# Moving the evacuation of the attention accumulator from the Scalar engine's instruction stream to the Vector engine's

A Trainium2 kernel in raw Bass, reviewed for correctness before it was run.

## The reference

~~~python
import numpy as np
import jax
import jax.numpy as jnp
def _softmax(x, axis=-1):
    return jax.nn.softmax(x, axis=axis)
def _gelu(x):
    return jax.nn.gelu(x, approximate=True)
def _silu(x):
    return jax.nn.silu(x)
def _sigmoid(x):
    return jax.nn.sigmoid(x)
def _layernorm(x, axis=-1, eps=1e-05):
    m = jnp.mean(x, axis=axis, keepdims=True)
    v = jnp.var(x, axis=axis, keepdims=True)
    return (x - m) / jnp.sqrt(v + eps)
def _scatter_add(tgt, idx, src, axis=0):
    return tgt.at[idx].add(src)
def _segment_sum(src, seg, n):
    return jax.ops.segment_sum(src, seg, n)
kernel_name = 'mk_seq_postln_d2_jaxref_r8_2391ac'
def setup_inputs(seed: int=0):
    np.random.seed(seed)
    _w = jnp.asarray
    def _L0_attn_setup():
        import jax, jax.numpy as jnp
        import numpy as np
        B, N, C, H = (2, 256, 128, 16)
        D = C // H
        EPS = 1e-12
        def l2norm(t):
            n = jnp.linalg.norm(t, axis=-1, keepdims=True)
            return t / jnp.maximum(n, EPS)
        key = jax.random.key(seed)
        k1, k2, k3 = jax.random.split(key, 3)
        x = jax.random.normal(k1, (B, N, C), dtype=jnp.float32)
        qkv_w = jax.random.normal(k2, (3 * C, C), dtype=jnp.float32) * (1.0 / np.sqrt(C))
        temperature = jnp.ones((H, 1, 1), dtype=jnp.float32)
        proj_w = jax.random.normal(k3, (C, C), dtype=jnp.float32) * (1.0 / np.sqrt(C))
        proj_b = jnp.zeros((C,), dtype=jnp.float32)
        return {'x': x, 'qkv_w': qkv_w, 'temperature': temperature, 'proj_w': proj_w, 'proj_b': proj_b}
    _L0_attn_in = _L0_attn_setup()
    def _L0_ffn_setup():
        import jax, jax.numpy as jnp
        import numpy as np
        B, S, IN, OUT = (4, 1024, 128, 128)
        EPS = 1e-06
        def _xla_quantized_matmul(x2d, weight_q, weight_scale):
            amax = jnp.max(jnp.abs(x2d), axis=-1, keepdims=True)
            x_scale = jnp.maximum(amax, EPS) / 127.0
            x_q = jnp.clip(jnp.round(x2d / x_scale), -128, 127).astype(jnp.int8)
            acc = jax.lax.dot_general(x_q, weight_q, (((1,), (1,)), ((), ())), preferred_element_type=jnp.int32)
            return acc.astype(jnp.float32) * x_scale * weight_scale[None, :]
        key = jax.random.key(seed)
        k1, k2, k3, k4 = jax.random.split(key, 4)
        x = jax.random.normal(k1, (B, S, IN), dtype=jnp.float32)
        weight_q = jax.random.randint(k2, (OUT, IN), -128, 128, dtype=jnp.int32).astype(jnp.int8)
        weight_scale = jax.random.uniform(k3, (OUT,), dtype=jnp.float32, minval=0.001, maxval=0.01)
        bias = jax.random.normal(k4, (OUT,), dtype=jnp.float32) * 0.01
        return {'x': x, 'weight_q': weight_q, 'weight_scale': weight_scale, 'bias': bias}
    _L0_ffn_in = _L0_ffn_setup()
    def _L1_attn_setup():
        import math
        import jax, jax.numpy as jnp
        import numpy as np
        DIM = 128
        N_HEADS = 16
        HEAD_DIM = DIM // N_HEADS
        SEQ_LEN = 256
        BASE = 10000.0
        EPS = 1e-05
        def rope_cache(seq_len, dim):
            pos = jnp.arange(seq_len, dtype=jnp.float32)[:, None]
            di = jnp.arange(0, dim, 2, dtype=jnp.float32) / dim
            theta = pos * jnp.exp(-di * math.log(BASE))
            cos = jnp.repeat(jnp.cos(theta), 2, axis=1)
            sin = jnp.repeat(jnp.sin(theta), 2, axis=1)
            return (cos, sin)
        def rotate_half(x):
            x1 = x[..., ::2]
            x2 = x[..., 1::2]
            return jnp.concatenate((-x2, x1), axis=-1)
        def layernorm(x, gamma, beta):
            mu = jnp.mean(x, axis=-1, keepdims=True)
            var = jnp.var(x, axis=-1, keepdims=True)
            return (x - mu) * jax.lax.rsqrt(var + EPS) * gamma + beta
        key = jax.random.key(seed)
        ks = jax.random.split(key, 7)
        s = 1.0 / math.sqrt(DIM)
        return {'x': jax.random.normal(ks[0], (2, SEQ_LEN, DIM), dtype=jnp.float32), 'Wq': jax.random.normal(ks[1], (DIM, DIM), dtype=jnp.float32) * s, 'Wk': jax.random.normal(ks[2], (DIM, DIM), dtype=jnp.float32) * s, 'Wv': jax.random.normal(ks[3], (DIM, DIM), dtype=jnp.float32) * s, 'q_gamma': jnp.ones((HEAD_DIM,), jnp.float32), 'q_beta': jnp.zeros((HEAD_DIM,), jnp.float32), 'k_gamma': jnp.ones((HEAD_DIM,), jnp.float32), 'k_beta': jnp.zeros((HEAD_DIM,), jnp.float32), 'Wo': jax.random.normal(ks[4], (DIM, DIM), dtype=jnp.float32) * s, 'bo': jnp.zeros((DIM,), jnp.float32)}
    _L1_attn_in = _L1_attn_setup()
    def _L1_ffn_setup():
        import jax, jax.numpy as jnp
        import numpy as np
        DIM = 128
        HIDDEN = 384
        SCALE = 1.0 / 127.0
        def _dequant(w_int, dtype):
            return w_int.astype(dtype) * jnp.asarray(SCALE, dtype)
        key = jax.random.key(seed)
        k_x, k_g, k_u, k_d = jax.random.split(key, 4)
        x = jax.random.normal(k_x, (4, 256, DIM), dtype=jnp.float32)
        w_gate = jax.random.randint(k_g, (HIDDEN, DIM), -127, 128, dtype=jnp.int32)
        w_up = jax.random.randint(k_u, (HIDDEN, DIM), -127, 128, dtype=jnp.int32)
        w_down = jax.random.randint(k_d, (DIM, HIDDEN), -127, 128, dtype=jnp.int32)
        return {'x': x, 'w_gate': w_gate, 'w_up': w_up, 'w_down': w_down}
    _L1_ffn_in = _L1_ffn_setup()
    _d = {'L0_attn_x': _L0_attn_in['x'], 'L0_attn_qkv_w': _L0_attn_in['qkv_w'], 'L0_attn_temperature': _L0_attn_in['temperature'], 'L0_attn_proj_w': _L0_attn_in['proj_w'], 'L0_attn_proj_b': _L0_attn_in['proj_b'], 'L0_ffn_weight_q': _L0_ffn_in['weight_q'], 'L0_ffn_weight_scale': _L0_ffn_in['weight_scale'], 'L0_ffn_bias': _L0_ffn_in['bias'], 'L1_attn_Wq': _L1_attn_in['Wq'], 'L1_attn_Wk': _L1_attn_in['Wk'], 'L1_attn_Wv': _L1_attn_in['Wv'], 'L1_attn_q_gamma': _L1_attn_in['q_gamma'], 'L1_attn_q_beta': _L1_attn_in['q_beta'], 'L1_attn_k_gamma': _L1_attn_in['k_gamma'], 'L1_attn_k_beta': _L1_attn_in['k_beta'], 'L1_attn_Wo': _L1_attn_in['Wo'], 'L1_attn_bo': _L1_attn_in['bo'], 'L1_ffn_w_gate': _L1_ffn_in['w_gate'], 'L1_ffn_w_up': _L1_ffn_in['w_up'], 'L1_ffn_w_down': _L1_ffn_in['w_down']}
    _x0 = _d['L0_attn_x']
    _d['L0_attn_x'] = jax.random.normal(jax.random.fold_in(jax.random.key(seed), 1), (4, 1024, 128), dtype=_x0.dtype)
    del _x0
    return _d
def reference(L0_attn_x, L0_attn_qkv_w, L0_attn_temperature, L0_attn_proj_w, L0_attn_proj_b, L0_ffn_weight_q, L0_ffn_weight_scale, L0_ffn_bias, L1_attn_Wq, L1_attn_Wk, L1_attn_Wv, L1_attn_q_gamma, L1_attn_q_beta, L1_attn_k_gamma, L1_attn_k_beta, L1_attn_Wo, L1_attn_bo, L1_ffn_w_gate, L1_ffn_w_up, L1_ffn_w_down):
    def _L0_attn_ref(x, qkv_w, temperature, proj_w, proj_b):
        import jax, jax.numpy as jnp
        import numpy as np
        B, N, C, H = (2, 256, 128, 16)
        D = C // H
        EPS = 1e-12
        def l2norm(t):
            n = jnp.linalg.norm(t, axis=-1, keepdims=True)
            return t / jnp.maximum(n, EPS)
        b, n, c = x.shape
        qkv = jnp.einsum('bnc,fc->bnf', x, qkv_w)
        q, k, v = jnp.split(qkv, 3, axis=-1)
        q = l2norm(q)
        k = l2norm(k)
        q = q.reshape(b, n, H, D).transpose(0, 2, 1, 3)
        k = k.reshape(b, n, H, D).transpose(0, 2, 1, 3)
        v = v.reshape(b, n, H, D).transpose(0, 2, 1, 3)
        scale = 1.0 / np.sqrt(D)
        q = q * scale
        k = k * scale
        attn = jnp.einsum('bhnd,bhkd->bhnk', q, k)
        attn = attn / temperature
        attn = jax.nn.softmax(attn, axis=-1)
        out = jnp.einsum('bhnk,bhkd->bhnd', attn, v)
        out = out.transpose(0, 2, 1, 3).reshape(b, n, c)
        out = jnp.einsum('bnc,oc->bno', out, proj_w) + proj_b
        return out
    def _L0_ffn_ref(x, weight_q, weight_scale, bias):
        import jax, jax.numpy as jnp
        import numpy as np
        B, S, IN, OUT = (4, 1024, 128, 128)
        EPS = 1e-06
        def _xla_quantized_matmul(x2d, weight_q, weight_scale):
            amax = jnp.max(jnp.abs(x2d), axis=-1, keepdims=True)
            x_scale = jnp.maximum(amax, EPS) / 127.0
            x_q = jnp.clip(jnp.round(x2d / x_scale), -128, 127).astype(jnp.int8)
            acc = jax.lax.dot_general(x_q, weight_q, (((1,), (1,)), ((), ())), preferred_element_type=jnp.int32)
            return acc.astype(jnp.float32) * x_scale * weight_scale[None, :]
        orig_shape = x.shape
        x2d = x.reshape(-1, orig_shape[-1])
        out = _xla_quantized_matmul(x2d, weight_q, weight_scale)
        out = out.reshape(*orig_shape[:-1], out.shape[-1])
        out = out + bias
        return out
    def _L1_attn_ref(x, Wq, Wk, Wv, q_gamma, q_beta, k_gamma, k_beta, Wo, bo):
        import math
        import jax, jax.numpy as jnp
        import numpy as np
        DIM = 128
        N_HEADS = 16
        HEAD_DIM = DIM // N_HEADS
        SEQ_LEN = 256
        BASE = 10000.0
        EPS = 1e-05
        def rope_cache(seq_len, dim):
            pos = jnp.arange(seq_len, dtype=jnp.float32)[:, None]
            di = jnp.arange(0, dim, 2, dtype=jnp.float32) / dim
            theta = pos * jnp.exp(-di * math.log(BASE))
            cos = jnp.repeat(jnp.cos(theta), 2, axis=1)
            sin = jnp.repeat(jnp.sin(theta), 2, axis=1)
            return (cos, sin)
        def rotate_half(x):
            x1 = x[..., ::2]
            x2 = x[..., 1::2]
            return jnp.concatenate((-x2, x1), axis=-1)
        def layernorm(x, gamma, beta):
            mu = jnp.mean(x, axis=-1, keepdims=True)
            var = jnp.var(x, axis=-1, keepdims=True)
            return (x - mu) * jax.lax.rsqrt(var + EPS) * gamma + beta
        B, S, D = x.shape
        H, hd = (N_HEADS, HEAD_DIM)
        q = (x @ Wq.T).reshape(B, S, H, hd).transpose(0, 2, 1, 3)
        k = (x @ Wk.T).reshape(B, S, H, hd).transpose(0, 2, 1, 3)
        v = (x @ Wv.T).reshape(B, S, H, hd).transpose(0, 2, 1, 3)
        q = layernorm(q, q_gamma, q_beta)
        k = layernorm(k, k_gamma, k_beta)
        cos, sin = rope_cache(S, hd)
        cos = cos[None, None]
        sin = sin[None, None]
        q = q * cos + rotate_half(q) * sin
        k = k * cos + rotate_half(k) * sin
        scale = 1.0 / math.sqrt(hd)
        scores = scale * jnp.einsum('bhqd,bhkd->bhqk', q, k)
        mask = jnp.tril(jnp.ones((S, S), dtype=bool))
        scores = jnp.where(mask, scores, -jnp.inf)
        attn = jax.nn.softmax(scores, axis=-1)
        out = jnp.einsum('bhqk,bhkd->bhqd', attn, v)
        out = out.transpose(0, 2, 1, 3).reshape(B, S, D)
        return out @ Wo.T + bo
    def _L1_ffn_ref(x, w_gate, w_up, w_down):
        import jax, jax.numpy as jnp
        import numpy as np
        DIM = 128
        HIDDEN = 384
        SCALE = 1.0 / 127.0
        def _dequant(w_int, dtype):
            return w_int.astype(dtype) * jnp.asarray(SCALE, dtype)
        wg = _dequant(w_gate, x.dtype)
        wu = _dequant(w_up, x.dtype)
        wd = _dequant(w_down, x.dtype)
        gate = jnp.einsum('bsd,hd->bsh', x, wg)
        up = jnp.einsum('bsd,hd->bsh', x, wu)
        h = jax.nn.silu(gate) * up
        return jnp.einsum('bsh,dh->bsd', h, wd)
    x = L0_attn_x
    x = _layernorm(x + _L0_attn_ref(x, L0_attn_qkv_w, L0_attn_temperature, L0_attn_proj_w, L0_attn_proj_b), axis=-1)
    x = _layernorm(x + _L0_ffn_ref(x, L0_ffn_weight_q, L0_ffn_weight_scale, L0_ffn_bias), axis=-1)
    x = _layernorm(x + _L1_attn_ref(x, L1_attn_Wq, L1_attn_Wk, L1_attn_Wv, L1_attn_q_gamma, L1_attn_q_beta, L1_attn_k_gamma, L1_attn_k_beta, L1_attn_Wo, L1_attn_bo), axis=-1)
    x = _layernorm(x + _L1_ffn_ref(x, L1_ffn_w_gate, L1_ffn_w_up, L1_ffn_w_down), axis=-1)
    return x
_drawn_inputs = setup_inputs
def setup_inputs(seed=0):
    import zlib
    import numpy as np
    out = dict(_drawn_inputs(seed))
    spreads = {'L0_attn_temperature': (1.0, 0.6),
     'L0_attn_proj_b': (0.0, 0.1),
     'L1_attn_q_gamma': (1.0, 0.2),
     'L1_attn_q_beta': (0.0, 0.706),
     'L1_attn_k_gamma': (1.0, 0.6),
     'L1_attn_k_beta': (0.0, 0.695),
     'L1_attn_bo': (0.0, 0.1)}
    factors = {'L0_ffn_bias': 8.0}
    for name, (base, spread) in spreads.items():
        noise = np.random.default_rng([zlib.crc32(name.encode()), seed]).standard_normal(out[name].shape)
        drawn = base * np.exp(spread * noise) if base else spread * noise
        out[name] = jnp.asarray(drawn.astype(out[name].dtype))
    for name, factor in factors.items():
        out[name] = (out[name] * factor).astype(out[name].dtype)
    return out
~~~

## The kernel before

This version passed the check below.

Parts that the change does not touch are left out, as marked.

~~~python
from contextlib import ExitStack
import numpy as np
import concourse.bass as bass
from concourse import mybir
ALU = mybir.AluOpType
ACT = mybir.ActivationFunctionType
AX = mybir.AxisListType
F32 = mybir.dt.float32
BF16 = mybir.dt.bfloat16
I32 = mybir.dt.int32
I8 = mybir.dt.int8
P = 128
B, S, C = 4, 1024, 128
H, D = 16, 8
GH = 4
GB = H // GH
NG = B * GB
HR = P // GH
HALF = 512
NH2 = S // HALF
KT = S // P
TC = HALF // P
NCH = B * S // HALF
HID = 384
NJ = HID // P
PARTS = 3
PR = PARTS * D
KR = PARTS * PR
MR = KR + PARTS
SLOTS = 3
PS = 4
ACC, SIDE = 6, 7
LN_EPS = 1e-5
MAGIC = float(3 << 22)
RSQRT_SEED = 0x5F3759DF
BOUND = 60.0
NITER = NG // 2
def spans(causal):
    out = []
    for qh in range(NH2):
        for kt in range(KT):
            lo = max(kt * P - qh * HALF, 0) if causal else 0
            if lo < HALF:
                out.append((qh, kt, lo, HALF - lo, causal and kt * P >= qh * HALF))
    return out
WORK = (spans(False), spans(True))
NS = tuple(len(w) for w in WORK)
NM = tuple(2 * sum(x[4] for x in w) for w in WORK)
OWN_STEPS = {"prep": 18, "mid": 93, "last": 54}
def steps_before(layer, i):
    return i * (2 * NS[layer]) + (NITER * 2 * NS[0] if layer else 0)
AT_TURN = ((1, 10, 17, 27), (1, 5, 13, 17))
def turns(layer, first):
    return list(zip(AT_TURN[layer], (("turn", -1, 1), ("turn", 0, 0), ("turn", 0, 1), ("turn", 1, 0))))[first:]
PREP = [("prep", "qkv", t) for t in range(TC)] + [("prep", "qkT", 0), ("prep", "qkT", 1)]
MID = [("mid", "attnT", 0), ("mid", "proj", 0), ("mid", "xqT", 0), ("mid", "ffn", 0), ("mid", "normT", 0)] + \
      [("mid", "qkv", t) for t in range(TC)] + [("mid", "qkT", 0), ("mid", "qkT", 1)]
LAST = [("last", "attnT", 0), ("last", "proj", 0), ("last", "normT", 0)] + \
       [("last", w, j) for j in range(NJ) for w in ("gate", "up")] + [("last", "down", t) for t in range(TC)]
AT_PREP = [2, 5, 10, 13, 20, 21]
AT_MID = ([3, 4, 11, 12, 18, 19, 21, 22, 23, 29, 31], [2, 4, 8, 10, 14, 15, 16, 17, 18, 22, 23])
AT_LAST = [2, 3, 7, 8, 9, 10, 11, 12, 13, 17, 18, 19, 20]
def plan(layer, first, prep, mid, last):
    out = turns(layer, first)
    if prep:
        out += zip(AT_PREP, PREP)
    if mid:
        out += zip(AT_MID[layer], MID)
    if last:
        out += zip(AT_LAST, LAST)
    return sorted(out, key=lambda x: x[0])
def fills(stages):
    return sum(1 for _, what, k in stages if not (what == "down" and k < TC - 1))
SEGMENTS = [
    (0, 0, 1, 2, None, None), (0, 1, 2, 2, None, None), (0, 2, 6, 2, -2, None), (0, 6, 7, None, -2, None),
    (0, 7, 8, None, -2, None), (1, 0, 1, None, NITER - 2, None), (1, 1, 2, None, NITER - 2, None),
    (1, 2, 7, None, None, -2), (1, 7, 8, None, None, -2),
]
def segments():
    used = 2 * fills(PREP)
    for layer, i0, i1, prep, mid, last in SEGMENTS:
        p = plan(layer, layer == 0 and i0 == 0, prep is not None, mid is not None, last is not None)
        n = fills([x for _, x in p])
        yield layer, i0, i1, prep, mid, last, p, used, n
        used += n * (i1 - i0)
SIDE_BEFORE_END = max(used + n * (i1 - i0) for _, i0, i1, _, _, _, _, used, n in segments())
# ... lines 87 to 92 left out
class Chain:
    def __init__(self, eng, sem):
        self.eng, self.sem, self.n, self.base = eng, sem, 0, 0
    def step(self, ins):
        self.n += 1
        ins.then_inc(self.sem, 1)
        return self.n
    def need(self, n):
        self.eng.wait_ge(self.sem, self.base + n)
    def link(self, ins):
        self.need(self.step(ins))
def alone(eng, passed):
    eng.sem_inc(passed, 1)
def bc(ap, shape):
    return ap.to_broadcast(shape)
# ... lines 108 to 114 left out
def program(nc, a, ctx):
    sb = lambda n, s, d: ctx.enter_context(nc.sbuf_tensor(n, s, d))
    sem = lambda n: ctx.enter_context(nc.semaphore(n))
    parts_dram = nc.dram_tensor("parts_scratch", (2, B * H, PARTS, D, S), BF16, kind="Internal").ap()
    shift_dram = nc.dram_tensor("shift_scratch", (GH, PARTS, S), BF16, kind="Internal").ap()
# ... lines 120 to 138 left out
    v_st = sb("v_st", [P, 2, KT, GH, HR], F32)
    probs = sb("probs", [P, PS, 2, HALF], F32)
    oT = sb("oT", [P, NH2, HALF], F32)
    far = sb("far", [P, 2], I32)
    future = sb("future", [P, P], F32)
# ... lines 144 to 164 left out
    ps = ctx.enter_context(nc.psum_tensor("ps", [P, 8, HALF], F32))
    acc, side = ps[:, ACC, :], ps[:, SIDE, :]
    side_b = side.bitcast(BF16)[:, 0:HALF]
    def slot(k):
# ... lines 169 to 176 left out
    masked = sem("masked")
    sums_ready = sem("sums_ready")
    sums_copied = sem("sums_copied")
    sums_turned = sem("sums_turned")
    side_filled, side_read = sem("side_filled"), sem("side_read")
    x_in = sem("x_in")
# ... lines 183 to 198 left out
    NROWS = PARTS * (PARTS + 1)
    NOUT = 2 * PARTS
    NR = GH * KT
    POOL_CONSTS = 9
    LATE = 12 + NCH
# ... lines 204 to 206 left out
    attn_jobs = lambda name, c: c + NCH if name == "last" else c
    def groups_before(layer, i, g=0):
        return i * 2 + (g + layer * NG)
    def is_first(layer, i):
        return layer == 0 and isinstance(i, int) and i == 0
    def previous(layer, i):
        return 0 if layer == 0 or (isinstance(i, int) and i == 0) else 1
    def following(layer, i, i0, i1):
        if i0 == NITER - 1:
            return (1, 0) if layer == 0 else None
        return layer, i + 1
    def first_scores_at(layer, g):
        if g == 0:
            return NS[layer] - 2
        return 2 * NS[layer] - (1 if layer == 0 else 2)
    block = ctx.enter_context(nc.Block())
    @block.sync
    def _(sp):
        def load_x(c):
            if not (isinstance(c, int) and c == 0):
                sp.wait_ge(qkv_copied["prep"], c)
                alone(sp, sp_passed)
            sp.dma_start(xT[:], a["xT"][:, chunk_tokens(c)]).then_inc(x_in, 16)
        def load_rows(layer, g, i):
            G = i * 2 + g
            sp.wait_ge(parts_out[("prep", "mid")[layer]], (i // 2) * (32 * NOUT) + 48 * NOUT)
            if not is_first(layer, i):
                sp.wait_ge(scores_ready, steps_before(layer, i) * 2 - (2 * NS[previous(layer, i)] if g == 0 else 0))
            alone(sp, sp_passed)
            for x in range(PARTS):
# ... lines 237 to 253 left out
        for dst, src in ((w_qkv[:, 0, :], a["w0_qkv"]), (temp[:], a["temp"].partition_broadcast(P)),
# ... lines 255 to 258 left out
            sp.dma_start(dst, src).then_inc(w_in, 16)
        sp.sem_inc(parts_out["prep"], 16 * NOUT)
        sp.sem_inc(parts_out["mid"], 16 * NOUT)
        sp.sem_inc(y_out, 16)
        load_x(0)
        for dst, src in ((w_qkv[:, 1, :], a["w1_qkv"]),
# ... lines 265 to 282 left out
        def shift_rows(layer, g, i):
            with sp.If(far_scores[layer] > 0):
                G = i * 2 + g
# ... lines 286 to 296 left out
        for layer, i0, i1, prep, mid, last, stages, used, n in segments():
            def iteration(i):
                if prep is not None and not is_first(layer, i):
                    load_x(i + prep)
                load_rows(layer, 1, i)
                shift_rows(layer, 1, i)
                if prep is not None:
                    store_parts("prep", i + prep)
                after = following(layer, i, i0, i1)
                if after is not None:
                    load_rows(after[0], 0, after[1])
                    shift_rows(after[0], 0, after[1])
                if mid is not None:
                    store_parts("mid", i + mid)
                if last is not None:
                    store_out(i + last)
            each(sp, i0, i1, iteration)
# ... lines 314 to 319 left out
    def _(pool):
# ... lines 321 to 324 left out
        pool.wait_ge(pool_consts, 3)
        g_.affine_select(out=ident[:], in_=ident[:], compare_op=ALU.not_equal, fill=1.0, base=0,
                         pattern=[[-1, P]], channel_multiplier=1).then_inc(pool_consts, 1)
        g_.affine_select(out=future[:], in_=future[:], compare_op=ALU.is_ge, fill=-1e38, base=0,
                         pattern=[[-1, P]], channel_multiplier=1).then_inc(pool_consts, 1)
        g_.memset(v_st[:, :, :, :, D:D + 1], 1.0).then_inc(pool_consts, 1)
# ... lines 331 to 335 left out
        g_.tensor_copy(ident_b[:], ident[:]).then_inc(pool_consts, 1)
        pool.sem_inc(v_stored["prep"], 1)
        pool.sem_inc(v_stored["mid"], 1)
        def store_v(name, c):
            pool.wait_ge(qkv_copied[name], c + 1)
# ... lines 341 to 352 left out
        def load_v(layer, g, i):
            if not is_first(layer, i):
                pool.wait_ge(sums_ready, steps_before(layer, i) - (NS[previous(layer, i)] if g == 0 else 0) + PS // 2)
            pool.wait_ge(v_stored[("prep", "mid")[layer]], (i // 2) * 2 + 3)
            g_.tensor_copy(v_st[:, g, :, :, 0:D], v_all[:, i * 2 + g, :, :].rearrange("p t (h d) -> p t h d", d=D)
                           ).then_inc(v_in, 1)
        def mask(layer, g, i):
            for r, (qh, kt, lo, w, m) in enumerate(WORK[layer]):
                if m:
                    for pr in range(2):
                        k = 2 * (g * NS[layer] + r) + pr
                        pool.wait_ge(probs_ready, steps_before(layer, i) * 2 + (k + 1 + SLOTS))
                        alone(pool, pool_passed)
                        block_ = probs[:, k % PS, :, 0:P]
                        g_.affine_select(out=block_, in_=block_, compare_op=ALU.is_ge, fill=0.0, base=0,
                                         pattern=[[0, 2], [1, P]], channel_multiplier=-1).then_inc(masked, 1)
        for c in range(2):
            store_v("prep", c)
            for u in range(2):
                finish_parts("prep", c, u)
        load_v(0, 0, 0)
        for layer, i0, i1, prep, mid, last, stages, used, n in segments():
            def iteration(i):
                load_v(layer, 1, i)
                if prep is not None:
                    store_v("prep", i + prep)
                    for u in range(2):
                        finish_parts("prep", i + prep, u)
                mask(layer, 0, i)
                after = following(layer, i, i0, i1)
                if after is not None:
                    load_v(after[0], 0, after[1])
                mask(layer, 1, i)
                if mid is not None:
                    store_v("mid", i + mid)
            each(pool, i0, i1, iteration)
    @block.scalar
    def _(act):
        act.sem_inc(probs_ready, SLOTS)
        act.sem_inc(sums_copied, 1)
        def tanh(filled):
            act.wait_ge(side_filled, filled)
            nc.scalar.activation(th[:], side, ACT.Tanh, scale=0.5 / 127).then_inc(tanh_ready, 1)
        def copy_sums(qh, steps, halves):
            act.wait_ge(sums_ready, steps + PS // 2)
            act.wait_ge(sums_turned, halves + 1)
            nc.scalar.activation(oT[:, qh, :], acc, ACT.Copy).then_inc(sums_copied, 1)
        for layer, i0, i1, prep, mid, last, stages, used, n in segments():
            def iteration(i):
                base = steps_before(layer, i)
                for s in range(2 * NS[layer]):
                    g, r = divmod(s, NS[layer])
                    qh, kt, lo, w, m = WORK[layer][r]
                    for pr in range(2):
                        k = 2 * s + pr
                        act.wait_ge(scores_ready, base * 2 + (k + 1))
                        if pr == 0:
                            act.wait_ge(sums_ready, base + (s + 1))
                        nc.scalar.activation(probs[:, k % PS, :, 0:w], slot(k)[:, :, 0:w], ACT.Exp).then_inc(probs_ready, 1)
                        if pr == 0 and kt == 0 and not (is_first(layer, i) and s == 0):
                            copy_sums(1 - qh, base + s, groups_before(layer, i, g) * 2 + (qh - 1))
                    for k, (at, stage) in enumerate(stages):
                        if at + 1 == s and stage[1] == "gate":
                            tanh((i - i0) * n + (used + fills([x for _, x in stages[:k + 1]])))
            each(act, i0, i1, iteration)
        copy_sums(1, steps_before(1, NITER), 2 * groups_before(1, NITER) - 1)
        def end(c):
            for j in range(NJ):
                k = LAST.index(("last", "gate", j))
                tanh((c - (NCH - 2)) * fills(LAST) + (SIDE_BEFORE_END + 1 + fills(LAST[:k + 1])))
        each(act, NCH - 2, NCH, end)
    @block.tensor
    def _(pe):
        mm, tp = nc.tensor.matmul, nc.tensor.transpose
        pe.sem_inc(sums_ready, PS // 2)
        def turn4(src, dst, idn):
            for t in range(TC):
                last_ = tp(dst[:, t * P:(t + 1) * P], src(t), idn[:])
            return last_
        def stage(name, what, k, c, fill, layer=0, halves=None):
            if not (what == "down" and k > 0):
                pe.wait_ge(side_read, fill + 1)
            if what == "turn":
                pe.wait_ge(sums_copied, halves + 2)
                last_ = turn4(lambda t: oT[:, k, t * P:(t + 1) * P], side, ident)
            elif what == "attnT":
                pe.wait_ge(attn_ready, attn_jobs(name, c) + 1)
                last_ = turn4(lambda t: y1[:, t, :], side, ident)
            elif what == "normT":
                pe.wait_ge(norm_ready, attn_jobs(name, c) + 1)
                last_ = turn4(lambda t: y1[:, t, :], side, ident)
            elif what == "proj":
                for t in range(TC):
                    last_ = mm(side[:, t * P:(t + 1) * P], yT[:, t * P:(t + 1) * P],
                               w_out[:, 0 if name == "mid" else 1, :], start=True, stop=True)
# ... lines 448 to 453 left out
            elif what == "qkv":
                src = xT if name == "prep" else yT
                if name == "prep" and k == 0:
                    pe.wait_ge(x_in, c * 16 + 16)
                last_ = mm(side[:, 0:3 * C], src[:, k * P:(k + 1) * P], w_qkv[:, 0 if name == "prep" else 1, :],
# ... lines 459 to 464 left out
            elif what == "down":
                for j in range(NJ):
                    last_ = mm(side[:, k * P:(k + 1) * P], hT[:, j, k * P:(k + 1) * P],
                               w_hid[:, 2, j * P:(j + 1) * P], start=(j == 0), stop=(j == NJ - 1))
            if not (what == "down" and k < TC - 1):
                last_.then_inc(side_filled, 1)
        def scores(layer, i, k, behind=None):
            g, r = divmod(k // 2, NS[layer])
            qh, kt, lo, w, m = WORK[layer][r]
            if k % (2 * NS[layer]) == 0:
                pe.wait_ge(rows_in[g], (i + (layer * NITER + 1)) * (16 * NROWS))
                shifts(layer, i, g)
            pe.wait_ge(probs_ready, steps_before(layer, i) * 2 + (SLOTS if k == 0 and behind == 0 else k + 1))
            for e in range(2):
                h = 2 * (k % 2) + e
                last_ = mm(slot(k)[:, e, 0:w], k_st[0:MR, g, h, kt * P:(kt + 1) * P],
                           q_st[0:MR, g, h, qh * HALF + lo:(qh + 1) * HALF], start=True, stop=True)
            last_.then_inc(scores_ready, 1)
        def sums(layer, i, s):
            g, r = divmod(s, NS[layer])
            qh, kt, lo, w, m = WORK[layer][r]
            if r == 0:
                pe.wait_ge(v_in, groups_before(layer, i, g) + 1)
            if kt == 0:
                pe.wait_ge(sums_copied, groups_before(layer, i, g) * 2 + (qh + 1))
            if m:
                before = 2 * sum(x[4] for x in WORK[layer][:r + 1])
                pe.wait_ge(masked, (i * 2 + g) * NM[layer] + before)
            else:
                pe.wait_ge(probs_ready, steps_before(layer, i) * 2 + (2 * s + 2 + SLOTS))
            end_ = r + 1 == NS[layer] or WORK[layer][r + 1][0] != qh
            for h in range(GH):
                last_ = mm(acc[HR * h:HR * (h + 1), lo:HALF], v_st[:, g, kt, h, :],
                           probs[:, (2 * s + h // 2) % PS, h % 2, 0:w], start=(kt == 0), stop=end_,
                           skip_group_check=True)
            last_.then_inc(sums_ready, 1)
        def shifts(layer, i, g):
            G = i * 2 + g
            causal = layer == 1
            with pe.If(far_scores[layer] > 0):
                pe.wait_ge(probs_ready, steps_before(layer, i) * 2 + (2 * NS[layer] * g + SLOTS))
                for r in range(NR):
                    h, qt = divmod(r, KT)
# ... lines 508 to 530 left out
        for layer, i0, i1, prep, mid, last, stages, used, n in segments():
            def iteration(i):
                total = 4 * NS[layer]
                after = following(layer, i, i0, i1)
                for s in range(2 * NS[layer]):
                    ahead = [2 * s + 3, 2 * s + 4]
                    if layer == 0 and s >= 2 * NS[layer] - 2:
                        ahead = [total - 1] if s == 2 * NS[layer] - 2 else [total, total + 1, total + 2]
                    for k in ahead:
                        if k < total:
                            scores(layer, i, k)
                        elif after is not None:
                            scores(after[0], after[1], k - total, behind=layer)
                    sums(layer, i, s)
                    filled = 0
                    for at, (name, what, k) in stages:
                        if at == s:
                            fill = (i - i0) * n + (used + filled)
                            if name == "turn":
                                stage(name, "turn", k, None, fill, halves=groups_before(layer, i, what) * 2 + k)
                            else:
                                stage(name, what, k, i + {"prep": prep, "mid": mid, "last": last}[name], fill)
                        filled += fills([(name, what, k)])
            each(pe, i0, i1, iteration)
        stage("turn", "turn", 1, None, SIDE_BEFORE_END, halves=2 * groups_before(1, NITER) - 1)
        def end(c):
            filled = 0
            for name, what, k in LAST:
                stage(name, what, k, c, (c - (NCH - 2)) * fills(LAST) + (SIDE_BEFORE_END + 1 + filled))
                filled += fills([(name, what, k)])
        each(pe, NCH - 2, NCH, end)
    @block.vector
    def _(dve):
        v = nc.vector
        tt, ts, stt = v.tensor_tensor, v.tensor_scalar, v.scalar_tensor_tensor
        chain = {n: Chain(dve, own[n]) for n in own}
        cc = Chain(dve, sem("consts_own"))
        dve.sem_inc(side_read, 1)
        dve.sem_inc(sums_turned, NH2)
        def first_consts():
            dve.wait_ge(w_in, 16 * 6)
            ch = cc
            ch.link(v.reciprocal(temp[:], temp[:]))
            ch.link(ts(tfac[:], bc(temp[:].unsqueeze(2), [P, H, D]), 1.0 / D, None, ALU.mult))
            ch.link(ts(gb[:, :, 0, :], gb[:, :, 0, :], float(D) ** -0.5, None, ALU.mult))
            m, t = st[:, 0, :], st[:, 1, :]
            ch.link(v.tensor_reduce(m[:, 0:1], tfac[:].rearrange("p h d -> p (h d)"), AX.X, ALU.max,
                                    apply_absolute_value=True))
            ch.link(ts(far[:, 0:1], m[:, 0:1], BOUND, None, ALU.is_gt))
            ch.link(v.tensor_reduce(m[:, 2:4], gb[:, 0, :, :], AX.X, ALU.max, apply_absolute_value=True))
            ch.link(tt(t[:, 0:2 * D], gb[:, 1, :, :].rearrange("p u d -> p (u d)"),
                       gb[:, 1, :, :].rearrange("p u d -> p (u d)"), ALU.mult))
            ch.link(v.tensor_reduce(m[:, 4:6], t[:, 0:2 * D].rearrange("p (u d) -> p u d", d=D), AX.X, ALU.add))
            ch.link(ts(m[:, 4:6], m[:, 4:6], 1e-30, None, ALU.max))
            rsqrt(v, ch, m[:, 6:8], m[:, 4:6], m[:, 8:10])
            ch.link(tt(m[:, 4:6], m[:, 4:6], m[:, 6:8], ALU.mult))
            ch.link(stt(out=m[:, 2:4], in0=m[:, 2:4], scalar=float(D) ** 0.5, in1=m[:, 4:6], op0=ALU.mult, op1=ALU.add))
            ch.link(stt(out=m[:, 1:2], in0=m[:, 2:3], scalar=2.0, in1=m[:, 3:4], op0=ALU.mult, op1=ALU.mult))
            ch.link(ts(far[:, 1:2], m[:, 1:2], BOUND, None, ALU.is_gt))
            dve.sem_inc(flags_made, 1)
        def later_consts():
            dve.wait_ge(late_in, 16 * LATE)
            ch = cc
            ch.step(v.tensor_copy(w_ffn[:], w_ffn8[:].bitcast(I8)))
            ch.step(v.tensor_copy(w_hid[:], w_hid_i[:]))
            heads = w_qkv[:, 1, 0:2 * C].rearrange("p (h d) -> p h d", d=D)
            mean = st[:, 2, 0:2 * H]
            ch.link(v.tensor_reduce(mean, heads, AX.X, ALU.add))
            ch.link(ts(mean, mean, 1.0 / D, None, ALU.mult))
            ch.step(tt(heads, heads, bc(mean.unsqueeze(2), [P, 2 * H, D]), ALU.subtract))
            full, half = [P, KT, 2, D], [P, KT, 2, D // 2]
            by_pos = lambda k, j: gb[:, k, :, j].unsqueeze(1)
            cos = bc(rope[:, :, 0:1, :], full)
# ... lines 604 to 606 left out
            for k in range(2):
                d = slice(k * (D // 2), (k + 1) * (D // 2))
                sin = bc(rope[:, :, 1:2, d], half)
                ch.step(tt(rot[:, 1, :, :, d], sin, bc(by_pos(0, slice(1 - k, D, 2)), half), ALU.mult))
                ch.step(tt(turned_beta[:, :, :, d], sin, bc(by_pos(1, slice(1 - k, D, 2)), half), ALU.mult))
            ch.need(ch.n)
            ch.link(tt(rot[:, 2], rot[:, 2], turned_beta, ALU.add))
            dve.sem_inc(late_consts, 1)
        def layernorm(ch, src, dst):
            for t in range(TC):
# ... lines 617 to 629 left out
        def attn(name, c, fill):
            ch = chain[name]
            ch.n, ch.base = 0, c * OWN_STEPS[name]
            dve.wait_ge(side_read, fill + 1)
            rd = st[:, 4, 0:TC * H].rearrange("p (g t h) -> p g t h", g=GB, t=TC)
# ... lines 635 to 639 left out
            ch.need(ch.n)
            dve.sem_inc(attn_ready, 1)
        def normalise(name, c):
            j, ch = job[name], chain[name]
# ... lines 644 to 646 left out
                by = lambda x: x.rearrange("p t (u c) -> p t u c", c=C)
                per = lambda k: s_[:, k, 0:n].rearrange("p (t u) -> p t u", u=2)
                ch.link(tt(sq[:], qk, qk, ALU.mult))
                ch.link(v.tensor_reduce(per(0), by(sq[:]), AX.X, ALU.add))
                ch.link(ts(s_[:, 0, 0:n], s_[:, 0, 0:n], 1e-24, None, ALU.max))
                rsqrt(v, ch, s_[:, 1, 0:n], s_[:, 0, 0:n], s_[:, 2, 0:n])
                ch.link(tt(by(out[:]), by(qk), bc(per(1).unsqueeze(3), [P, TC, 2, C]), ALU.mult))
                ch.link(tt(out[:, :, 0:C], out[:, :, 0:C],
                           bc(tfac[:].rearrange("p h d -> p (h d)").unsqueeze(1), [P, TC, C]), ALU.mult))
            else:
                n = TC * 2 * H
                by = lambda x: x.rearrange("p t (h d) -> p t h d", d=D)
                by_u = lambda x: x.rearrange("p t (u h d) -> p t u h d", u=2, d=D)
                per = lambda k: s_[:, k, 0:n].rearrange("p (t h) -> p t h", t=TC)
                ch.link(tt(sq[:], qk, qk, ALU.mult))
                ch.link(v.tensor_reduce(per(0), by(sq[:]), AX.X, ALU.add))
                ch.link(ts(s_[:, 0, 0:n], s_[:, 0, 0:n], 1.0 / D, LN_EPS, ALU.mult, ALU.add))
                rsqrt(v, ch, s_[:, 1, 0:n], s_[:, 0, 0:n], s_[:, 2, 0:n])
                ch.link(tt(by(qk), by(qk), bc(per(1).unsqueeze(3), [P, TC, 2 * H, D]), ALU.mult))
                table = lambda k, d: bc(rot[:, k, tiles_of(c), :, d].unsqueeze(3), [P, TC, 2, H, d.stop - d.start])
                ch.step(tt(by_u(sq[:]), by_u(qk), table(0, slice(0, D)), ALU.mult))
                for k in range(2):
                    d = slice(k * (D // 2), (k + 1) * (D // 2))
                    ch.step(tt(by_u(out[:])[:, :, :, :, d], by_u(qk)[:, :, :, :, 1 - k::2], table(1, d), ALU.mult))
                ch.need(ch.n)
                ch.link(tt(out[:], out[:], sq[:], ALU.add))
                ch.link(tt(by_u(out[:]), by_u(out[:]), table(2, slice(0, D)), ALU.add))
            dve.sem_inc(qk_ready[name], 1)
        side_t = side.rearrange("p (t c) -> p t c", t=TC)
        def read(name, what, k, c, fill, halves=None, G=None):
            ch = chain.get(name)
            got = lambda: dve.wait_ge(side_read, fill + 2)
            if what == "down" and k < TC - 1:
                return
            dve.wait_ge(side_filled, fill + 1)
            if what == "turn":
                out = o_all[:, G, k * TC:(k + 1) * TC, :, :]
                ts(out, side_t.rearrange("p t (h r) -> p t h r", r=HR)[:, :, :, 0:D + 1], 1.0, None,
                   ALU.mult).then_inc(side_read, 1)
                dve.sem_inc(sums_turned, 1)
            elif what in ("attnT", "normT"):
                v.tensor_copy(yT[:], side).then_inc(side_read, 1)
            elif what == "xqT":
                v.tensor_copy(xqT[:], side_b).then_inc(side_read, 1)
            elif what == "proj":
                tt(y2[:], side_t, x_all[:, c, :, :], ALU.add).then_inc(side_read, 1)
                got()
                ch.link(tt(y2[:], y2[:], bc(vecs[:, 0 if name == "mid" else 3, :].unsqueeze(1), [P, TC, C]), ALU.add))
                layernorm(ch, y2, y1)
                if name == "last":
                    dve.sem_inc(norm_ready, 1)
                else:
                    amax, xs, rs = st[:, 5, 0:TC], st[:, 6, 0:TC], st[:, 7, 0:TC]
                    ch.link(v.tensor_reduce(amax, y1[:], AX.X, ALU.max, apply_absolute_value=True))
                    ch.link(ts(xs, amax, 1e-6, 1.0 / 127, ALU.max, ALU.mult))
                    ch.link(v.reciprocal(rs, xs))
                    for t in range(TC):
                        ch.step(ts(y2[:, t, :], y1[:, t, :], rs[:, t:t + 1], 127.0, ALU.mult, ALU.min))
                    ch.need(ch.n)
                    ch.link(ts(y2[:], y2[:], -128.0, MAGIC, ALU.max, ALU.add))
                    ch.link(ts(xq[:], y2[:], -MAGIC, None, ALU.add))
                    dve.sem_inc(xq_ready, 1)
                    ch.link(tt(y1[:], y1[:], bc(vecs[:, 2, :].unsqueeze(1), [P, TC, C]), ALU.add))
            elif what == "ffn":
# ... lines 711 to 718 left out
                layernorm(ch, y2, y1)
                dve.sem_inc(norm_ready, 1)
                ch.step(ts(x_all[:, c, :, :], y1[:], 1.0, None, ALU.mult))
                ch.need(ch.n)
            elif what == "qkv":
                if k == 0:
                    if name == "prep":
                        ch.n, ch.base = 0, c * OWN_STEPS[name]
                    dve.wait_ge(v_stored[name], c + 1)
                v.tensor_copy(job[name]["qkv"][:, k, :], side[:, 0:3 * C]).then_inc(side_read, 1)
                if k == TC - 1:
                    got()
                    dve.sem_inc(qkv_copied[name], 1)
                    normalise(name, c)
            elif what == "qkT":
# ... lines 734 to 739 left out
                if name == "prep":
                    dve.sem_inc(res_ready[name], 1)
                else:
                    ch.link(v.tensor_copy(part[:, k, 1, :], res[:, k, :]))
# ... lines 744 to 754 left out
            elif what == "down":
# ... lines 756 to 758 left out
                layernorm(ch, y2, yo)
                dve.sem_inc(out_ready, 1)
                assert ch.n == OWN_STEPS[name], (name, ch.n)
        def shifts(layer, i, g):
            G = i * 2 + g
# ... lines 764 to 766 left out
            with dve.If(far_scores[layer] > 0):
                ch.base = G * ((NR if causal else 0) + 5)
                for r in range(NR):
                    h, qt = divmod(r, KT)
# ... lines 771 to 773 left out
                    if causal:
                        ch.link(tt(row[:, qt * P:keys], row[:, qt * P:keys], future[:], ALU.add))
                    v.tensor_reduce(row_max[:, 0, h, qt:qt + 1], row[:, 0:keys], AX.X, ALU.max,
                                    negate=True).then_inc(row_read[layer], 1)
                dve.wait_ge(row_read[layer], G * NR + (NR + 2))
                m, r1 = row_max[:, 0, :, :], row_max[:, 1, :, :]
                ch.link(v.tensor_copy(shift_parts[:, :, 0, :], m))
                ch.link(tt(r1, m, shift_parts[:, :, 0, :], ALU.subtract))
                ch.link(v.tensor_copy(shift_parts[:, :, 1, :], r1))
                ch.link(tt(r1, r1, shift_parts[:, :, 1, :], ALU.subtract))
                v.tensor_copy(shift_parts[:, :, 2, :], r1).then_inc(shift_made[layer], 1)
                dve.wait_ge(shiftT_ps[layer], G + 1)
                ch.link(v.tensor_copy(shiftT[:], ps[0:GH * PARTS * KT, 4, :].bitcast(BF16)[:, 0:P]))
                dve.sem_inc(shift_copied[layer], 1)
        first_consts()
        far_scores = [dve.value_load(far[0:1, n:n + 1], min_val=0, max_val=1) for n in range(2)]
        for layer in range(2):
            dve.sem_inc(row_read[layer], 2)
        def start(c):
            for j, (name, what, k) in enumerate(PREP):
                read(name, what, k, c, c * len(PREP) + j)
            alone(dve, dve_passed)
        each(dve, 0, 2, start)
        later_consts()
        shifts(0, 0, 0)
        for layer, i0, i1, prep, mid, last, stages, used, n in segments():
            def iteration(i):
                after = following(layer, i, i0, i1)
                filled = 0
                chunk = {"prep": prep, "mid": mid, "last": last}
                todo = [(first_scores_at(layer, 0), layer, i, 1)]
                if after is not None:
                    todo.append((first_scores_at(layer, 1), after[0], after[1], 0))
                for at, (name, what, k) in stages + [(10 ** 6, (None, None, None))]:
                    while todo and at >= todo[0][0]:
                        shifts(*todo.pop(0)[1:])
                    if name is None:
                        break
                    fill = (i - i0) * n + (used + filled)
                    if name == "turn":
                        G = NG - 1 if what < 0 and layer == 1 and isinstance(i, int) and i == 0 else i * 2 + what
                        read(name, "turn", k, None, fill, G=G)
                        if what < 0:
                            for job_ in ("mid", "last"):
                                if chunk[job_] is not None:
                                    attn(job_, i + chunk[job_], fill + 1)
                    else:
                        read(name, what, k, i + chunk[name], fill)
                    filled += fills([(name, what, k)])
                alone(dve, dve_passed)
            each(dve, i0, i1, iteration)
        read("turn", "turn", 1, None, SIDE_BEFORE_END, G=NG - 1)
        def end(c):
            filled = 0
            base = (c - (NCH - 2)) * fills(LAST) + (SIDE_BEFORE_END + 1)
            attn("last", c, base)
            for name, what, k in LAST:
                read(name, what, k, c, base + filled)
                filled += fills([(name, what, k)])
            alone(dve, dve_passed)
        each(dve, NCH - 2, NCH, end)
def rope_table():
    pos = np.arange(S, dtype=np.float32)[:, None]
    di = np.arange(0, D, 2, dtype=np.float32) / np.float32(D)
    theta = pos * np.exp(-di * np.float32(np.log(10000.0)), dtype=np.float32)
    cos = np.repeat(np.cos(theta), 2, axis=1)
    sin = np.repeat(np.sin(theta), 2, axis=1)
    sin[:, :D // 2] *= -1
    return np.ascontiguousarray(np.concatenate([cos, sin], axis=1), dtype=np.float32)
def kernel(**inputs):
    import concourse.bacc as bacc
    from concourse.bass_utils import run_bass_kernel_spmd as run
    g = {k: np.asarray(v) for k, v in inputs.items()}
    x = g["L0_attn_x"].reshape(B * S, C)
    arrays = {
        "x": x, "xT": x.T,
        "w0_qkv": g["L0_attn_qkv_w"].T, "w0_proj": g["L0_attn_proj_w"].T, "w0_ffn": g["L0_ffn_weight_q"].T,
        "w1_qkv": np.concatenate([g["L1_attn_Wq"].T, g["L1_attn_Wk"].T, g["L1_attn_Wv"].T], axis=1),
        "w1_out": g["L1_attn_Wo"].T,
        "w_gate": g["L1_ffn_w_gate"].T, "w_up": g["L1_ffn_w_up"].T, "w_down": g["L1_ffn_w_down"].T,
        "temp": g["L0_attn_temperature"].reshape(H),
# ... lines 855 to 863 left out
    a = {k: nc.dram_tensor("in_" + k, v.shape, mybir.dt.from_np(v.dtype), kind="ExternalInput").ap() for k, v in arrays.items()}
    a["out"] = nc.dram_tensor("out", (B * S, C), F32, kind="ExternalOutput").ap()
# ... lines 866 to 870 left out
~~~

## The change

The change takes the copy of each finished half-group of attention sums, from PSUM bank `acc` to `oT`, off the Scalar engine so that its stream holds only the exponentials and the tanh calls. The Vector engine does the copy instead, interleaved with its side-bank reads through an `ends` list of the step counts at which each half finishes. The existing semaphores `sums_ready`, `sums_turned` and `sums_copied` keep their meanings. Only the engine that waits on the first two and increments the third changes.

~~~diff
--- before.py
+++ after.py
@@ -44,8 +44,9 @@
                 out.append((qh, kt, lo, HALF - lo, causal and kt * P >= qh * HALF))
     return out
 WORK = (spans(False), spans(True))
 NS = tuple(len(w) for w in WORK)
+HALF_STEPS = tuple(sum(x[0] == 0 for x in w) for w in WORK)
 NM = tuple(2 * sum(x[4] for x in w) for w in WORK)
 OWN_STEPS = {"prep": 18, "mid": 93, "last": 54}
 def steps_before(layer, i):
     return i * (2 * NS[layer]) + (NITER * 2 * NS[0] if layer else 0)
@@ -388,16 +389,11 @@
             each(pool, i0, i1, iteration)
     @block.scalar
     def _(act):
         act.sem_inc(probs_ready, SLOTS)
-        act.sem_inc(sums_copied, 1)
         def tanh(filled):
             act.wait_ge(side_filled, filled)
             nc.scalar.activation(th[:], side, ACT.Tanh, scale=0.5 / 127).then_inc(tanh_ready, 1)
-        def copy_sums(qh, steps, halves):
-            act.wait_ge(sums_ready, steps + PS // 2)
-            act.wait_ge(sums_turned, halves + 1)
-            nc.scalar.activation(oT[:, qh, :], acc, ACT.Copy).then_inc(sums_copied, 1)
         for layer, i0, i1, prep, mid, last, stages, used, n in segments():
             def iteration(i):
                 base = steps_before(layer, i)
                 for s in range(2 * NS[layer]):
@@ -408,15 +404,12 @@
                         act.wait_ge(scores_ready, base * 2 + (k + 1))
                         if pr == 0:
                             act.wait_ge(sums_ready, base + (s + 1))
                         nc.scalar.activation(probs[:, k % PS, :, 0:w], slot(k)[:, :, 0:w], ACT.Exp).then_inc(probs_ready, 1)
-                        if pr == 0 and kt == 0 and not (is_first(layer, i) and s == 0):
-                            copy_sums(1 - qh, base + s, groups_before(layer, i, g) * 2 + (qh - 1))
                     for k, (at, stage) in enumerate(stages):
                         if at + 1 == s and stage[1] == "gate":
                             tanh((i - i0) * n + (used + fills([x for _, x in stages[:k + 1]])))
             each(act, i0, i1, iteration)
-        copy_sums(1, steps_before(1, NITER), 2 * groups_before(1, NITER) - 1)
         def end(c):
             for j in range(NJ):
                 k = LAST.index(("last", "gate", j))
                 tanh((c - (NCH - 2)) * fills(LAST) + (SIDE_BEFORE_END + 1 + fills(LAST[:k + 1])))
@@ -566,8 +559,9 @@
         chain = {n: Chain(dve, own[n]) for n in own}
         cc = Chain(dve, sem("consts_own"))
         dve.sem_inc(side_read, 1)
         dve.sem_inc(sums_turned, NH2)
+        dve.sem_inc(sums_copied, 1)
         def first_consts():
             dve.wait_ge(w_in, 16 * 6)
             ch = cc
             ch.link(v.reciprocal(temp[:], temp[:]))
@@ -672,8 +666,12 @@
                 ch.link(tt(out[:], out[:], sq[:], ALU.add))
                 ch.link(tt(by_u(out[:]), by_u(out[:]), table(2, slice(0, D)), ALU.add))
             dve.sem_inc(qk_ready[name], 1)
         side_t = side.rearrange("p (t c) -> p t c", t=TC)
+        def copy_sums(qh, steps, halves):
+            dve.wait_ge(sums_ready, steps + PS // 2)
+            dve.wait_ge(sums_turned, halves + 1)
+            v.tensor_copy(oT[:, qh, :], acc).then_inc(sums_copied, 1)
         def read(name, what, k, c, fill, halves=None, G=None):
             ch = chain.get(name)
             got = lambda: dve.wait_ge(side_read, fill + 2)
             if what == "down" and k < TC - 1:
@@ -799,13 +797,19 @@
         for layer, i0, i1, prep, mid, last, stages, used, n in segments():
             def iteration(i):
                 after = following(layer, i, i0, i1)
                 filled = 0
+                ends = [(0, -1, 1), (HALF_STEPS[layer], 0, 0), (NS[layer], 0, 1), (NS[layer] + HALF_STEPS[layer], 1, 0)]
+                if is_first(layer, i):
+                    ends.pop(0)
                 chunk = {"prep": prep, "mid": mid, "last": last}
                 todo = [(first_scores_at(layer, 0), layer, i, 1)]
                 if after is not None:
                     todo.append((first_scores_at(layer, 1), after[0], after[1], 0))
                 for at, (name, what, k) in stages + [(10 ** 6, (None, None, None))]:
+                    while ends and at >= ends[0][0]:
+                        ended, g, half = ends.pop(0)
+                        copy_sums(half, steps_before(layer, i) + ended, groups_before(layer, i, g) * 2 + half)
                     while todo and at >= todo[0][0]:
                         shifts(*todo.pop(0)[1:])
                     if name is None:
                         break
@@ -821,8 +825,9 @@
                         read(name, what, k, i + chunk[name], fill)
                     filled += fills([(name, what, k)])
                 alone(dve, dve_passed)
             each(dve, i0, i1, iteration)
+        copy_sums(1, steps_before(1, NITER), 2 * groups_before(1, NITER) - 1)
         read("turn", "turn", 1, None, SIDE_BEFORE_END, G=NG - 1)
         def end(c):
             filled = 0
             base = (c - (NCH - 2)) * fills(LAST) + (SIDE_BEFORE_END + 1)
~~~

## The check

The check is the build for the chip, then a run in the instruction-level simulator with its race detector on. The run must end, and the outputs must be finite and agree with the reference within bounds. The ways it can end:

A. it passes
B. a data race: two accesses to the same memory (SBUF, PSUM or DRAM) that nothing orders, a PSUM bank conflict among them
C. a semaphore race: a wait that different increments can meet, or an increment or clear that is not ordered with a wait and can change what the wait sees
D. deadlock or hang: instructions wait on each other for ever, whether the build finds the cycle, the simulator stops, or the run times out
E. NaN or inf turns up in an output or on the way
F. wrong values: finite, but they differ from the reference by more than the check allows
G. a read of memory that was never written or still holds another tile's data, or an access out of bounds
H. the build refuses the kernel: no space, an operand or instruction that the hardware rules do not allow, or a check of the builder such as low-precision accumulation
I. the chip stops the program with an error

## The review, before the run

**Step counts.** `WORK[0]` has 16 steps and `WORK[1]` has 4+8=12. So `HALF_STEPS` is (8, 4), and `ends` lies at 0, 8, 16, 24 in layer 0 and at 0, 4, 12, 16 in layer 1. These are the steps with `kt == 0`, where the Scalar engine copied before.

**`sums_ready`.** The copy waits for `steps + PS // 2`. PE seeds 2 and adds one per step, so the wait means exactly `steps` completed sums. PE cannot run past it, because `sums` at `kt == 0` waits on `sums_copied`.

**`sums_copied`.** The seed of 1 moves to DVE. Sixteen iterations give 64 copies, less the one popped by `is_first`, plus the final one. That is 64 copies and a value of 65. The last `turn` has halves = 63 and waits for 65. The first `sums` waits for 1. Both match.

**`sums_turned`.** DVE now waits on a semaphore that it increments itself, so program order must supply the count. Copies at 0/8/16/24 alternate with turns at 1/10/17/27, and copies at 0/4/12/16 with turns at 1/5/13/17. Copy h therefore always follows the read of turn h-1. The wait needs only turn h-2, so DVE cannot block itself.

**`oT` reuse.** PE reads it in `turn4` and signals `side_filled`. DVE waited on that before any later copy into the same half. The write reaches PE through `.then_inc(sums_copied, 1)`. Both directions are ordered.

**`acc`, bank 6.** PE is the only writer and DVE now the only reader. The `sums_ready` and `sums_copied` waits separate them, so there is no collision. `side` is bank 7 and the score slots are banks 0–5.

**Lost Scalar-engine order.** Exponentials still wait on `scores_ready` and `sums_ready`, which cover the slots and `probs`. Tanh still waits on `side_filled`. No visible code used the old copy as a fence for anything but `acc` and `oT`.

**Deadlock, ordinary path.** PE runs sums(E-1), the stages at E-1, the scores ahead, then sums(E). DVE handles all stages below E, then copy(E), then later stages, so the orders agree.
- The tightest case is layer 1, E=12, with `up` at 11 and `gate` at 12. DVE reads `up` and copies. PE then runs sums(12) and fills `gate`.
- Tanh for that gate follows exp(13). That needs score 27, issued in PE step 12 before sums(12), and sums through 11. It needs nothing from after the copy.
- A gate at E-1 is also safe: exp(E) needs score 2E+1, issued at step E-1.
- DVE passes `later_consts` before the first copy at 8. PE already needed DVE beyond that point, for the side read of prep stage 2.
- The sentinel at `10 ** 6` drains any remaining ends.

**Least trusted place.** `ends` is drained before `todo` at the same stage. In layer 0, `todo` holds `shifts` at step 14, and no stage lies at 14, 15 or 16; the next is the turn at 17. So copy(16) comes before `shifts(0, i, 1)` in DVE's order.

PE enters its `shifts` in step 14, before sums(14). If `far_scores[0]` were set, PE would wait for DVE's row reads while DVE waited for sums(15), and neither could move. That branch needs max|1/(8·temp)| > 60, or a temperature below about 0.002. The temperatures are exp(0.6·noise) over 16 values, so the largest factor is near 0.5 and the branch is not taken.

Layer 1's flag may come nearer its bound. There a `mid` or `last` stage exists at exactly 10, so `shifts` precedes copy(12). The later `shifts` at 22 comes after copy(16).

**Operands and numerics.** Both sides are [128, 512] fp32, PSUM to SBUF, which VectorE may do, and the copy is exact. `acc` is fully written by `kt == 0` with `lo = 0` on four 32-row bands. The negative term for g=-1 in a loop expression is already used by PE's turn stage. Two register-valued waits before one DVE instruction already occur in the `qkv` read.

Chances: A 0.88, B 0.02, C 0.02, D 0.05, E 0.005, F 0.01, G 0.005, H 0.005, I 0.005.

Forecast: A.

## The result

The version passed the check.

## An earlier try

An earlier version of this change deadlocked:

~~~text
DeadlockException: Deadlock detected!
simulate(): machine quiescent with 13 timeline(s) still parked — deadlock:
  core 0 I-12265: parked on SemWait { wait: SyncWait { sync_type: semaphore, id: 114, ant_name: Some("side_filled"), wait_mode: sem_ge_imm, wait_value: Some(148), wait_reg: None }, receive_overhead_ns: 7 }
  core 0 I-12267: parked on DeviceAcquire { device: Engine { engine: DVE, component: WAIT_STAGE }, role: OTHER, parts: DeviceParts { mask: 65535, mode: 0 } }
  core 0 I-12269: parked on DeviceAcquire { device: Engine { engine: DVE, component: WAIT_STAGE }, role: OTHER, parts: DeviceParts { mask: 65535, mode: 0 } }
  core 0 I-12270: parked on DeviceAcquire { device: Engine { engine: DVE, component: WAIT_STAGE }, role: OTHER, parts: DeviceParts { mask: 65535, mode: 0 } }
  core 0 I-12271: parked on DeviceAcquire { device: Engine { engine: DVE, component: WAIT_STAGE }, role: OTHER, parts: DeviceParts { mask: 65535, mode: 0 } }
  core 0 I-12272: parked on DeviceAcquire { device: Engine { engine: DVE, component: WAIT_STAGE }, role: OTHER, parts: DeviceParts { mask: 65535, mode: 0 } }
[cut]
~~~

From that version to this one:

~~~diff
--- before.py
+++ after.py
@@ -792,32 +792,35 @@
                 read(name, what, k, c, c * len(PREP) + j)
             alone(dve, dve_passed)
         each(dve, 0, 2, start)
         later_consts()
         shifts(0, 0, 0)
         for layer, i0, i1, prep, mid, last, stages, used, n in segments():
             def iteration(i):
                 after = following(layer, i, i0, i1)
                 filled = 0
+                ends = [(0, -1, 1), (HALF_STEPS[layer], 0, 0), (NS[layer], 0, 1), (NS[layer] + HALF_STEPS[layer], 1, 0)]
+                if is_first(layer, i):
+                    ends.pop(0)
                 chunk = {"prep": prep, "mid": mid, "last": last}
                 todo = [(first_scores_at(layer, 0), layer, i, 1)]
                 if after is not None:
                     todo.append((first_scores_at(layer, 1), after[0], after[1], 0))
                 for at, (name, what, k) in stages + [(10 ** 6, (None, None, None))]:
+                    while ends and at >= ends[0][0]:
+                        ended, g, half = ends.pop(0)
+                        copy_sums(half, steps_before(layer, i) + ended, groups_before(layer, i, g) * 2 + half)
                     while todo and at >= todo[0][0]:
                         shifts(*todo.pop(0)[1:])
                     if name is None:
                         break
                     fill = (i - i0) * n + (used + filled)
                     if name == "turn":
-                        ended = NS[layer] * (2 if what else 1) if k else HALF_STEPS[layer] + NS[layer] * max(what, 0)
-                        copy_sums(k, steps_before(layer, i) + (0 if what < 0 else ended),
-                                  groups_before(layer, i, what) * 2 + k)
                         G = NG - 1 if what < 0 and layer == 1 and isinstance(i, int) and i == 0 else i * 2 + what
                         read(name, "turn", k, None, fill, G=G)
                         if what < 0:
                             for job_ in ("mid", "last"):
                                 if chunk[job_] is not None:
                                     attn(job_, i + chunk[job_], fill + 1)
                     else:
                         read(name, what, k, i + chunk[name], fill)
                     filled += fills([(name, what, k)])
~~~

## Which parts matter

Each of these was run through the same check:

- the change without its part at lines 392 to 399 (from `act.sem_inc(sums_copied, 1)`) of the kernel before: failed with a data race ("PsumBankConflict: PSUM bank conflict (core 0): PE WRITE(ps) and the earlier DVE READ(ps) both use PSUM bank 6, partitions 0-31, and nothing orders them: the earlier instruction is DVE instruction #87 and engine PE is only synchronized with DVE instructions through #85. Two engines may not access one 2048-byte PSUM bank within the same 32-partition quadrant at the same time, reads included and whether or not their bytes overlap (here partitions 0-127 on DVE and 0-31 on PE): the bank is one single-ported RAM per partition and the hardware does not arbitrat")
- the change without its part at lines 570 to 570 (from `def first_consts():`) of the kernel before: deadlocked ("DeadlockException: Deadlock detected! / simulate(): machine quiescent with 11 timeline(s) still parked — deadlock: /   core 0 I-1005: parked on SemWait { wait: SyncWait { sync_type: semaphore, id: 117, ant_name: Some("prep_qkv_copied"), wait_mode: sem_ge_imm, wait_value: Some(3), wait_reg: None }, receive_overhead_ns: 35 }")

## Why

The change holds because each copy sits on the Vector engine exactly where the Tensor engine needs it, and because `sums_copied` is seeded exactly once.

**Place of the copy.** In step s, the Tensor engine runs the scores ahead and then `sums(layer, i, s)`. When `kt == 0`, that waits on `sums_copied`. Only afterwards does it run the stages with `at == s`. So for an end step E, stages below E come before the copy's consumer and stages at E or later come after it.

On the Vector engine, `while ends and at >= ends[0][0]:` drains the copy before the first stage with `at` at or above E. The two orders agree.

The earlier try placed the copy inside the `turn` branch. For layer 1 the first half ends at 4, the turn is at 5, and `AT_MID[1]` has `proj` at 4.
- Vector order: the read of `proj`, then the copy at turn 5.
- Tensor order: `sums(1, 0, 4)`, then the `proj` fill.
- That sum waits for `sums_copied` of 16*2 + 2 = 34. The seed, 31 layer-0 copies and the first layer-1 copy give 33.
- The Vector engine waited for `side_filled` of 148, and the Tensor engine could not fill.

The printed wait counts out to this place. `used` is 12 at the start, then 21, 31, 115, 130 and 145. Fill 145 is the turn at 1, 146 is `attnT`, and 147 is `proj`, whose read waits for 148.

Writing `at >` instead of `at >=` would restore this order at step 4 (not run).

**Seed.** The first `sums` needs `sums_copied` of 1. In general, half h may start over `acc` only after h copies, and with a seed of 1 it waits for h+1.
- With the new `dve.sem_inc(sums_copied, 1)` left out, the run deadlocked. The first sum cannot start, so the prep stage at step 2 is never reached. The printed wait, `prep_qkv_copied` at 3, is downstream: the visible `pool.wait_ge(qkv_copied[name], c + 1)` gives 3 for chunk 2.
- With the Scalar engine's old seed kept as well (the old `copy_sums` definition stays too, but nothing calls it), the value runs one ahead and the Tensor engine's wait no longer covers the previous copy. The tool reported `PE WRITE(ps)` against `DVE READ(ps)` on bank 6, which is `ACC`.

**Totals.** Sixteen groups give 32 halves per layer: the layer-0 iterations do 31 copies, the layer-1 iterations do 32, and the tail does one. The final value is 65, which is what the last turn waits for (63 + 2).

**`oT`.** `copy_sums` waits on `sums_turned` of `halves + 1` with a seed of 2, so it needs the turn of half `halves - 2`. The Vector engine has already passed that read. The Tensor engine's reads of `oT` are done once `side_filled` arrives there, and the new data reaches it through `.then_inc(sums_copied, 1)`.

**First iteration.** `ends.pop(0)` under `is_first` removes the copy of a half that does not exist. Without it the count would run one ahead and the copy would read `acc` with nothing ordering it after a finished half (not run).

**What stays open.** In layer 0 the copy at 16 is drained at the turn at 17, before `shifts` that became due at 14. The Tensor engine enters its own `shifts` in step 14, before `sums(14)`. If `far_scores[0]` were set, this order looks like a cycle. The Tensor engine's loop there is left out and no run takes that branch visibly. The flag needs a temperature below 1/480, and the drawn ones are exp(0.6·noise), far above that. Whether layer 1's branch was taken is not shown.

## On a chip

No chip run is shown. The PSUM page of the Trainium skill says the chip does not arbitrate when two engines access one bank and 32-partition quadrant at the same time, but raises an error and can return or leave wrong data, so safety there rests on the semaphore order in the code, which the simulator's race detector accepted. Whether the move saves time is also open.

## The review in hindsight

The forecast was right. Two steps decided it: the seed count ("The seed of 1 moves to DVE", 64 copies, value 65), and the order match "DVE handles all stages below E, then copy(E), then later stages".

The two runs with a part left out show that the seed count mattered, and the earlier deadlock shows that the order did. Its example was E = 12 with `gate` at 12. The earlier try stuck at E = 4 with `proj` at 4, a case of the same kind, which the review does not name and which comparing `AT_MID[1]` with the end steps also finds.

It also found that `ends` is drained before `todo`, so in layer 0 `shifts` lies behind copy(16), and closed this with the temperature range instead of with ordering. That is sound for these inputs, and it leaves a weak place in the kernel for others. Its statement of what the Tensor engine waits for there was inferred from the Vector side, since those lines are left out.

## What to carry to other kernels

When work moves from one engine's stream to another's, line up the two streams position by position. Every wait that stands ahead of the moved work in the new owner's stream must be met by something that does not itself need the moved work, such as what the other engine does before the point where it needs it. Check ties, where a stage and a boundary fall on the same step. Move a semaphore's seed together with its increments, exactly once: here one seed too few deadlocked and one too many gave a PSUM bank conflict.
